# A change to a kernel

A Trainium2 kernel in raw Bass. Each change is traced through the code before it is run; then its result is given, and at the end why.

## The inputs

The reference program's inputs, by name, type and shape:

~~~text
L0_attn_x: float32 [4, 1024, 512]
L0_attn_qkv_w: float32 [1536, 512]
L0_attn_qkv_norm_w: float32 [512]
L0_attn_proj_w: float32 [512, 512]
L0_attn_proj_norm_w: float32 [512]
L0_attn_norm_w: float32 [512]
L0_attn_s: float32 [16]
L0_ffn_w_gate: float32 [2048, 512]
L0_ffn_w_up: float32 [2048, 512]
L0_ffn_w_down: float32 [512, 2048]
~~~

## The kernel

This version passes the check below. Parts that the changes do not touch are left out, as marked.

~~~python
import numpy as np
import concourse.bass as bass
from concourse import mybir
F32, F16, U32, I32 = mybir.dt.float32, mybir.dt.float16, mybir.dt.uint32, mybir.dt.int32
ALU = mybir.AluOpType
ACT = mybir.ActivationFunctionType
AX = mybir.AxisListType
P = 128
D = 512
KT = D // P
HEADS, HD = 16, 32
HPG = P // HD
GROUPS = HEADS // HPG
BATCH, SEQ = 4, 1024
TOK = BATCH * SEQ
BLK = 512
TPB = BLK // P
BPB = SEQ // BLK
NBLK = TOK // BLK
HALF = 2 * P
HID = 2048
HT = HID // P
NQ = 4
HPQ = HT // NQ
STEPS = 2 * GROUPS
SMALL = 280
LN_EPS, RMS_EPS, OUT_EPS = 1e-5, float(np.finfo(np.float32).eps), 1e-6
MAGIC = 1.5 * 2.0 ** 23
LEAST = 1e-12
X_SCALE = 2.0 ** 10
H_SCALE = 2.0 ** 9
QKV_SCALE = 2.0 ** -4
SCORE_SCALE = 2.0 ** -20
QL_SCALE = 2.0 ** -24
OUT_UNIT = 2.0 ** 32
class Count:
    def __init__(self, nc, name, per, before=0):
        self.sem, self.per, self.before = nc.alloc_semaphore(name), per, before
    def at(self, blk, k):
        if isinstance(blk, int):
            return self.before + self.per * blk + k
        return blk * self.per + (self.before + k)
def attention(fill, inner, head):
    f = lambda n: [x for x in (next(fill, None) for _ in range(n)) if x]
    seq = [("Q", 0), ("K", 0), ("V", 0), ("V", 1)] + f(head)
    for s in range(STEPS):
        after, last = s == GROUPS, s + 1 == STEPS
        a, b, c, d, n = inner(s)
        seq += [("SC", s, 0)] + f(a) + [("KT", s)] + [("NR", 0)] * after + [("ST", 0)] * last + f(b)
        seq += [("KV", s), ("O", s, 0)] + [("XN", 0)] * last + [("SC", s, 1)]
        if not last:
            seq += [("Q", s + 1), ("K", s + 1)]
        seq += [("ZT", 0)] * after + f(c) + [("PJ", 0), ("ZT", 1)] * after + f(d) + [("O", s, 1)]
        seq += [("PJ", 1)] * after
        if s + 1 == GROUPS:
            seq += [("V", 2), ("NA", 0), ("V", 3), ("NA", 1)]
        seq += f(n)
    seq += [("TX", 0), ("TX", 1), ("NA", 2), *f(1), ("NA", 3), *f(1), ("NR", 1), ("TH", 0), ("TH", 1), *f(1),
            ("ZT", 2), ("ST", 1), *f(1), ("PJ", 2), ("ZT", 3), ("XN", 1), *f(1), ("TX", 2), ("TX", 3), ("PJ", 3), *f(1),
            ("TH", 2), ("TH", 3)]
    return seq + list(fill)
DVE_KINDS = ("Q", "K", "V", "KT", "KV", "SC", "O", "ZT", "PJ", "D", "TX", "TH", "NA", "NR", "ST", "XN", "U", "WA", "WT", "RD",
             "HX", "FT", "QN", "SS", "SO", "HD", "WN")
def halves_late(seq):
    out, kept = [], []
    def needs(it, low):
        if it[0] == "U" or low[0] == "SL" and it[0] == "SC" or low == ("SL", *it[1:]):
            return True
        return low[0] == "UL" and it[0] == "D" and low[1] < HPQ * (it[1] + 1)
    for it in seq:
        for low in [x for x in kept if needs(it, x)]:
            out.append(low)
            kept.remove(low)
        out.append(it)
        if it[0] in DVE_KINDS and it[0] + str(it[-1]) != "O0":
            out, kept = out + kept, []
        kept += {"U": [("UL", it[1])], "SC": [("SL", *it[1:])]}.get(it[0], [])
    return out + kept
TILES = [[(kind, h) for h in range(HPQ * q, HPQ * (q + 1)) for kind in ("G", "U")] for q in range(NQ)]
DOWN = [[("D", q, c) for c in range(TPB)] for q in range(NQ)]
def mix(q):
    return [x for n in range(TPB) for x in (*TILES[q][2 * n:2 * n + 2], DOWN[q - 1][n])]
def schedule():
    last = STEPS - 1
    return halves_late(attention(iter(TILES[0] + mix(1) + mix(2) + TILES[3] + DOWN[2] + DOWN[3]),
                                 lambda s: (1, 1, 1, 1, int(s < last)), 2))
def first_schedule():
    quarters = lambda kind, n: [(kind, n, i) for i in range(4)]
    hidden = lambda n: [(kind, n, i) for i in range(4) for kind in ("WH", "WC")]
    at = {
        ("G", 0): [("EL", 0), ("S4", 0), *quarters("WA", 0), ("N4", 0), ("SA", 0), ("WT", 0), ("FX", 0), ("FX", 1),
                   *quarters("WA", 1), ("FX", 2), ("FX", 3), ("EM", 0), ("MS", 0), ("WT", 1), *hidden(0), ("WL", 2),
                   *hidden(1), ("WL", 3), ("SA", 1)],
        ("U", 0): [("QN", 0)],
        ("G", 1): [("SA", 2)],
        ("U", 1): [("SA", 3), *quarters("WA", 2), ("SS", 0)],
        ("G", 2): [("WT", 2), ("SO", 0), *quarters("WA", 3)],
        ("U", 2): [*hidden(2), ("RD", 0), ("WL", 4)],
        ("G", 3): [("WT", 3), ("UM", 0), ("RD", 1)],
        ("U", 3): [*hidden(3), ("UM", 1), ("WL", 5), ("RD", 2)],
        ("G", 4): [("HX", 0), ("HX", 1), ("RD", 3)],
        ("U", 4): [("HX", 2), ("HX", 3), *quarters("WA", 4)],
        ("G", 5): [("FT", 0), ("FT", 1), ("SA", 4)],
        ("U", 5): [("FT", 2), ("FT", 3)],
        ("G", 6): [("WT", 4), *hidden(4)[:2], ("SO", 1)],
        ("U", 6): [*hidden(4)[2:4], ("RD", 4), ("HD", 0), ("WN", 0)],
        ("G", 7): [*hidden(4)[4:6], *quarters("WA", 5)],
        ("U", 7): [*hidden(4)[6:], ("WL", 6)],
    }
    rest = ("-", 0)
    later = []
    for n in range(5, len(PIECES)):
        later += [*quarters("WA", n) * (n > 5), rest, rest, ("WT", n), rest, *hidden(n), ("WL", n + 2)]
    later = iter([x for x in later if x[1] < len(PIECES)])
    fill = iter(TILES[0] + TILES[1] + DOWN[0] + TILES[2] + DOWN[1] + TILES[3] + DOWN[2] + DOWN[3])
    seq = [next(fill) for _ in range(16)]
    out = [x for it in seq for x in at.pop(it, []) + [it]]
    for it in attention(fill, lambda s: (0, 1, 1, int(s == STEPS - 1), 1), 0):
        out.append(it)
        for unit in later:
            out.append(unit)
            if unit[0] not in ("WH", "WL"):
                break
    out = halves_late([it for it in out if it != rest])
    assert not at, at
    for q in range(NQ):
        for kind, it in (("gate", ("G", HPQ * q)), ("up", ("U", HPQ * q)), ("down", ("D", q, 0))):
            assert out.index(("WC", PIECES.index((kind, q)), 3)) < out.index(it), (kind, q)
    return out
PIECES = [("gate", 0), ("up", 0), ("gate", 1), ("up", 1), ("down", 0), ("gate", 2), ("up", 2), ("down", 1),
          ("gate", 3), ("up", 3), ("down", 2), ("down", 3)]
SEQUENCE = schedule()
SEQUENCE_0 = first_schedule()
POOL_TERNARY = 2
DVE_PIECES = 2
FIRST_HEADS = 3
FIRST = {"TX": "FX", "TH": "FT"}
N_SHARED = 4
def y_adds(blk):
    return [it for it in (SEQUENCE_0 if isinstance(blk, int) else SEQUENCE) if it[0] in ("D", "PJ")]
def pooled(blk):
    kinds = ("V", "Q", "K", "KT", "KV", "ZT", "PJ", "TX", "TH", "D", "FX", "FT", "WT", "SO")
    return [it for it in (SEQUENCE_0 if isinstance(blk, int) else SEQUENCE) if it[0] in kinds]
assert len(pooled(None)) % N_SHARED == 0
assert pooled(0)[-N_SHARED:] == pooled(None)[-N_SHARED:] and y_adds(0)[-N_SHARED:] == y_adds(None)[-N_SHARED:]
def build(nc, x, qkv_t, proj_t, gate_t, up_t, down_t, qn_w, on_w, pn_w, s_row, s_part, out):
    def sb(name, shape, dt):
        return nc.alloc_sbuf_tensor(name, shape, dt)
    wg = [sb(f"wg_{n}", [P, KT, HID], F16) for n in ("hi", "lo")]
    wu = [sb(f"wu_{n}", [P, KT, HID], F16) for n in ("hi", "lo")]
    wd = [sb(f"wd_{n}", [P, HT, D], F16) for n in ("hi", "lo")]
    wq = sb("wq", [P, KT, 3 * D], F16)
    wp = sb("wp", [P, KT, D], F16)
    stage = sb("stage", [P, 2, 4, 512], F32)
    arena = sb("arena", [P, 8192], F32)
    gated = [[arena[:, 2048 * b + 1024 * n:2048 * b + 1024 * (n + 1)].bitcast(F16)
              .rearrange("p (t n) -> p t n", t=HPQ) for n in range(2)] for b in range(2)]
    y = arena[:, 4096:6144].rearrange("p (c n) -> p c n", c=TPB)
    o = arena[:, 6144:7168].rearrange("p (c n) -> p c n", c=2)
    osq = arena[:, 7168:7680]
    z = [arena[:, 7680 + 256 * n:7936 + 256 * n].bitcast(F16).rearrange("p (k t) -> p k t", k=KT)
         for n in range(2)]
    xt = [sb(f"xt_{n}", [P, KT, BLK], F16) for n in ("hi", "lo")]
    ht = [sb(f"ht_{n}", [P, KT, BLK], F16) for n in ("hi", "lo")]
    xin = sb("xin", [P, 2, D], F32)
    v = [sb(f"v_{n}", [P, 2, D], F16) for n in ("hi", "lo")]
    q_parts = sb("q_parts", [P, 2, HALF], F16)
    k_parts = sb("k_parts", [P, 2, HALF], F16)
    q_stack, k_stack = (sb(n, [3 * HD, HPG, HALF], F16) for n in ("q_stack", "k_stack"))
    ql = sb("ql", [P, 2, HALF], F32)
    kl = sb("kl", [P, HALF], F32)
    kt = [k_parts[:, n, :] for n in range(2)]
    kvm = kl[:, :].rearrange("p (c t) -> p c t", c=2)
    state = sb("state", [P, 2, GROUPS, P], F32)
    state1 = sb("state1", [P, P], F32)
    sm = sb("sm", [P, HPG, P], F32)
    smp = [sb(f"sm_{n}", [P, HPG, P], F16) for n in ("hi", "lo")]
    sg = sb("sg", [P, BLK], F32)
    ramp_diff, ramp, ramp_back = sm[:, 2, :], sm[:, 3, :], sm[:, 0, :]
    first = kl[:, :]
    st6_0 = first[:, 0:24].rearrange("p (c n) -> p c n", c=TPB)
    mv_0 = first[:, 24:32].rearrange("p (c n) -> p c n", c=TPB)
    var_0 = first[:, 32:44].rearrange("p (a c) -> p a c", a=3)
    rs_0 = first[:, 44:52].rearrange("p (a c) -> p a c", a=2)
    mhalf_0 = first[:, 52:60]
    x_late = wd[0][:, 3 * HPQ:4 * HPQ, :].rearrange("p i n -> p (i n)").bitcast(F32).rearrange("p (c n) -> p c n", c=2)
    mask = sb("mask", [P, HEADS, P], F32)
    lam_q = sb("lam_q", [P, GROUPS, P], F32)
    lam_k = sb("lam_k", [P, GROUPS, P], F32)
    diag = sb("diag", [P, P], F32)
    qn_b = sb("qn_b", [P, D], F32)
    on2_b = sb("on2_b", [P, D], F32)
    op_b = sb("op_b", [P, D], F32)
    ident = sb("ident", [P, P], F32)
    small, used = sb("small", [P, SMALL], F32), [0]
    def table(*shape):
        start = used[0]
        used[0] += int(np.prod(shape))
        assert used[0] <= SMALL
        flat = small[:, start:used[0]]
        return flat if len(shape) == 1 else flat.rearrange("p (a b) -> p a b", a=shape[0])
    sr = table(HEADS)
    sp = table(GROUPS)
    head = table(4, HEADS)
    part = table(6, GROUPS)
    pm = table(16)
    pm4 = table(4)
    am = table(16)
    p2 = table(16)
    ip = table(16)
    ws = table(16)
    sgate = table(NQ)
    cu = table(NQ)
    cd = table(NQ)
    keep = table(2, NBLK)
    beta = table(16)
    st6 = table(2, 6)
    idle = table(1)
    mv = table(2, 2)
    var_ab = table(3, 2)
    rs = table(2, 2)
    mhalf = table(4)
    nrm = table(5, 2)
    banks = [nc.alloc_psum_tensor(f"bank{n}", [P, 512], F32) for n in range(8)]
    b_gate, b_up, b_sc, b_o = banks[0], banks[1], banks[2], banks[3]
    shared = banks[4:8]
    def bank_of(it, blk):
        order = pooled(blk)
        key = (FIRST[it[0]], it[1]) if ahead(blk) and it[0] in FIRST else it
        return shared[(order.index(key) - len(order)) % N_SHARED]
    def ahead(blk):
        return isinstance(blk, int) and blk < 0
    C = lambda name, per, before=0: Count(nc, name, per, before)
    pe = {k: C("pe_" + k, n, b) for k, n, b in (
        ("V", 4, 0), ("Q", 8, 0), ("K", 8, 0), ("KT", 8, 0), ("KV", 8, 0), ("SC", 16, 0), ("O", 16, 0),
        ("ZT", 4, 1), ("PJ", 4, 0), ("TX", 4, 4), ("TH", 4, 4), ("G", 16, 0), ("U", 16, 0), ("D", 16, 0))}
    ac = {k: C("act_" + k, n, b) for k, n, b in (
        ("V", 4, 0), ("Q", 8, 0), ("K", 8, 0), ("KT", 8, 0), ("SM", 16, 0), ("SQ", 4, 0), ("Z", 4, 0),
        ("TX", 4, 4), ("TH", 4, 4), ("SILU", 16, 1), ("GH", 16, 0))}
    ve = {k: C("dve_" + k, n, b) for k, n, b in (
        ("V", 4, 0), ("Q", 8, 1), ("K", 8, 1), ("KT", 8, 1), ("KVM", 8, 1), ("S1", 8, 0), ("S2", 8, 0),
        ("SM", 16, 1), ("SL", 16, 0), ("OUT", 8, 1), ("SUM", 4, 1), ("U", 2, 0), ("ZN", 4, 0), ("Z", 4, 1),
        ("Y", 20, 21), ("XN", 4, 4), ("H", 4, 4), ("TX", 4, 4), ("TH", 4, 4), ("VAR", 2, 0),
        ("GT", 16, 1), ("GL", 16, 1), ("CHAIN", 12, 0), ("KEEP", 1, 0), ("QL", 8, 0), ("KL", 8, 0))}
    po = {k: C("pool_" + k, n, b) for k, n, b in (("RS", 2, 0), ("R", 2, 0))}
    ld_x = [C(f"ld_x{n}", 32) for n in range(2)]
    ld_y, st_y = C("ld_y", 16), C("st_y", 64, 16)
    stacked = {k: C("stacked_" + k, 3 * 16 * STEPS) for k in ("Q", "K")}
    def sem(name):
        return nc.alloc_semaphore(name)
    ld_qn, ld_on, ld_first = sem("ld_qn"), sem("ld_on"), [sem(f"ld_first{c}") for c in range(TPB)]
    ld_tab, ld_proj = sem("ld_tab"), sem("ld_proj")
    ld_qkv = [sem(f"ld_qkv{n}") for n in range(KT)]
    ld_piece = [sem(f"ld_piece{n}") for n in range(2)]
    s_ident, s_pool, s_arg, s_exp, s_mask, s_tab = (sem(n) for n in (
        "ident", "pool_chain", "exponents", "exp", "masked", "tables"))
    s_pro, s_sum, s_tern, s_red, s_scale, s_whi, s_ones, s_abs, s_clip = (sem(n) for n in (
        "pro_chain", "beta_sum", "ternary", "piece_max", "piece_scale", "piece_hi",
        "beta_total", "beta_part", "clipped"))
    s_inverse, s_tern_pool, s_total = sem("beta_inverse"), sem("ternary_pool"), sem("beta_read")
    s_spread, s_allmax = sem("piece_max_spread"), sem("piece_max_read")
    s_var0, s_rs0 = sem("first_variance"), sem("first_scale")
    s_wlo = {"dve": sem("piece_lo_dve"), "pool": sem("piece_lo_pool")}
    dram = {"gate": gate_t, "up": up_t, "down": down_t}
    def slot(n):
        return stage[:, n % 2, :, :]
    def piece_parts(n, i):
        kind, q = PIECES[n]
        if kind == "down":
            return [w[:, HPQ * q + i, :] for w in wd]
        h = HPQ * q + i
        return [w[:, :, P * h:P * (h + 1)] for w in (wg if kind == "gate" else wu)]
    def piece_raw(n, i):
        return slot(n)[:, i, :] if PIECES[n][0] == "down" else slot(n)[:, :, P * i:P * (i + 1)]
    def cut(n, quarters=4):
        if n < DVE_PIECES:
            return s_wlo["dve"], 4 * n + quarters
        return s_wlo["pool"], 4 * (n - DVE_PIECES) + quarters
    def raw(c):
        if c < KT:
            w = wd[1 - c // 2][:, :, :].rearrange("p i n -> p (i n)").bitcast(F32)
            return w[:, 3 * D * (c % 2):3 * D * (c % 2 + 1)], wq[:, c, :]
        return arena[:, 6144:8192], wp[:, :, :].rearrange("p k n -> p (k n)")
    def x_tile(blk, c):
        return x_late[:, c % 2, :] if ahead(blk) and c >= 2 else xin[:, c % 2, :]
    def shared_free(it, blk):
        order = pooled(blk)
        key = (FIRST[it[0]], it[1]) if ahead(blk) and it[0] in FIRST else it
        n = order.index(key)
        wrapped = n < N_SHARED
        if wrapped and isinstance(blk, int):
            return None
        other = order[n - N_SHARED]
        kind, k = other[0], other[1] + 1
        if kind == "WT":
            return s_allmax, k
        if kind == "SO":
            return s_total, k
        if kind in ("FX", "FT"):
            cnt = ve["TX" if kind == "FX" else "TH"]
            return cnt.sem, cnt.at(-1, k)
        if kind in ("D", "PJ"):
            cnt, k = ve["Y"], y_adds(blk).index(other) + 1
        else:
            cnt = ve[{"ZT": "Z", "KV": "KVM"}.get(kind, kind)]
        return cnt.sem, cnt.at(blk, k - (cnt.per if wrapped else 0))
    def tensor_item(e, it, blk):
        kind = it[0]
        if kind in ("V", "Q", "K", "KT", "KV", "ZT", "PJ", "TX", "TH", "D"):
            free = shared_free(it, blk)
            if free:
                e.wait_ge(*free)
            bank = bank_of(it, blk)
        def products(dst, lhs, rhs, start=True, stop=True):
            for n, (a, b) in enumerate(zip(lhs, rhs)):
                last = e.matmul(dst, a, b, start=start and n == 0, stop=stop and n == len(lhs) - 1)
            return last
        if kind == "V":
            c = it[1]
            if c == 0 and isinstance(blk, int):
                e.wait_ge(s_tern, POOL_TERNARY)
                e.wait_ge(s_tern_pool, KT - POOL_TERNARY)
# ... lines 323 to 326 left out
        elif kind in ("Q", "K"):
            s = it[1]
            a, j = divmod(s, GROUPS)
            if (kind, s) == ("Q", 0) and isinstance(blk, int):
                e.wait_ge(s_tern, POOL_TERNARY)
                e.wait_ge(s_tern_pool, KT - POOL_TERNARY)
# ... lines 333 to 363 left out
        elif kind == "O":
# ... lines 365 to 374 left out
            for h in range(HPG):
                f = slice(P * j + HD * h, P * j + HD * (h + 1))
                last = products(b_o[:, P * c + HD * h:P * c + HD * (h + 1)],
                                [smp[0][:, h, :], smp[0][:, h, :], smp[1][:, h, :]],
                                [v[n][:, c, f] for n in (0, 1, 0)], start=False, stop=h == HPG - 1)
# ... lines 380 to 386 left out
        elif kind == "PJ":
            c = it[1]
            if c == 0 and isinstance(blk, int):
                e.wait_ge(s_tern_pool, KT + 1 - POOL_TERNARY)
            e.wait_ge(ve["Z"].sem, ve["Z"].at(blk, c + 1))
# ... lines 392 to 400 left out
        elif kind in ("G", "U"):
            h = it[1]
            if (kind, h) == ("G", 0):
                e.wait_ge(ve["TX"].sem, ve["TX"].at(blk, 0))
            if isinstance(blk, int):
                e.wait_ge(*cut(PIECES.index(("gate" if kind == "G" else "up", h // HPQ)), h % HPQ + 1))
            t = slice(P * h, P * (h + 1))
# ... lines 408 to 411 left out
        elif kind == "D":
            _, q, c = it
            e.wait_ge(ve["GL"].sem, ve["GL"].at(blk, HPQ * (q + 1)))
            if c == 0 and isinstance(blk, int):
                e.wait_ge(*cut(PIECES.index(("down", q))))
            g, t = gated[q % 2], slice(P * c, P * (c + 1))
            products(bank[:, :], [g[n][:, i, t] for i in range(HPQ) for n in (0, 0, 1)],
                     [wd[n][:, HPQ * q + i, :] for i in range(HPQ) for n in (0, 1, 0)]).then_inc(pe["D"].sem, 1)
    def scalar_item(e, it, blk):
# ... lines 421 to 424 left out
        elif kind in ("Q", "K"):
            parts = q_parts if kind == "Q" else k_parts
            e.wait_ge(pe[kind].sem, pe[kind].at(blk, it[1] + 1))
            if it[1] or not isinstance(blk, int):
                e.wait_ge(stacked[kind].sem, stacked[kind].at(blk, 48 * it[1]))
            e.activation(parts[:, 0, :], bank_of(it, blk)[:, 0:HALF], ACT.Copy, scale=QKV_SCALE).then_inc(ac[kind].sem, 1)
# ... lines 431 to 457 left out
            e.wait_ge(pe["G"].sem, pe["G"].at(blk, h + 1))
# ... lines 459 to 466 left out
    def vector_item(e, it, blk):
        kind = it[0]
        def lo(dst, src, scale, hi, ready, k):
            e.wait_ge(ready.sem, ready.at(blk, k))
            if scale == 1.0:
                return e.tensor_tensor(dst, src, hi, ALU.subtract)
            return e.scalar_tensor_tensor(out=dst, in0=src, scalar=scale, in1=hi, op0=ALU.mult, op1=ALU.subtract)
        def link(ins):
            chain[0] += 1
            ins.then_inc(ve["CHAIN"].sem, 1)
            e.wait_ge(ve["CHAIN"].sem, ve["CHAIN"].at(blk, chain[0]))
# ... lines 478 to 524 left out
        elif kind == "O":
# ... lines 526 to 530 left out
            e.wait_ge(pe["ZT"].sem, pe["ZT"].at(blk, 2 * a))
            if s == 0 and isinstance(blk, int):
                e.wait_ge(s_tern_pool, KT + 1 - POOL_TERNARY)
            e.tensor_tensor(o[:, :, P * j:P * (j + 1)].rearrange("p c (h d) -> p c h d", h=HPG),
                            b_o[:, 0:HALF].rearrange("p (c h d) -> p c h d", c=2, h=HPG),
                            head[:, 3, HPG * j:HPG * (j + 1)].unsqueeze(1).unsqueeze(3).to_broadcast([P, 2, HPG, HD]),
                            ALU.mult).then_inc(ve["OUT"].sem, 1)
        elif kind == "NA":
# ... lines 539 to 548 left out
                                   op0=ALU.mult, op1=ALU.add).then_inc(ve["U"].sem, 1)
# ... lines 550 to 604 left out
            e.wait_ge(pe["U"].sem, pe["U"].at(blk, h + 1))
# ... lines 606 to 613 left out
    def pool_item(e, it, blk):
        if it[0] == "ST":
            e.wait_ge(ve["VAR"].sem, ve["VAR"].at(blk, it[1] + 1))
            e.tensor_tensor(rs[:, :, :], var_ab[:, 0:2, :], mhalf[:, :].rearrange("p (a b) -> p a b", a=2), ALU.pow)\
                .then_inc(po["RS"].sem, 1)
        elif it[0] == "NR":
            e.wait_ge(ve["U"].sem, ve["U"].at(blk, it[1] + 1))
            e.tensor_tensor(nrm[:, 4, :], nrm[:, 3, :], mhalf[:, 0:2], ALU.pow).then_inc(po["R"].sem, 1)
    def rows(start, n):
        return slice(start, start + n) if isinstance(start, int) else bass.ds(start, n)
    def stack_item(e, it, blk):
        kind, s = it
        parts, stack, hi_at, lo_at = ((q_parts, q_stack, (0, 2), 1) if kind == "Q" else (k_parts, k_stack, (0, 1), 2))
        e.wait_ge(ac[kind].sem, ac[kind].at(blk, s + 1))
        for g in hi_at:
            e.dma_start(stack[HD * g:HD * (g + 1), :, :], parts[:, 0, :]).then_inc(stacked[kind].sem, 16)
        e.wait_ge(ve[kind + "L"].sem, ve[kind + "L"].at(blk, s + 1))
        e.dma_start(stack[HD * lo_at:HD * (lo_at + 1), :, :], parts[:, 1, :]).then_inc(stacked[kind].sem, 16)
    def load_x(e, blk, row, c):
        if ahead(blk):
            e.dma_start(x_tile(blk, c), x[rows(row + P * c, P), :]).then_inc(ld_first[c], 16)
            return
        e.wait_ge(pe["TH"].sem, pe["TH"].at(blk, c - 1))
        e.dma_start(xin[:, c % 2, :], x[rows(row + P * c, P), :]).then_inc(ld_x[c % 2].sem, 16)
    def blocks(e, body):
        body(0)
        with e.Fori(1, NBLK) as blk:
            body(blk)
    with nc.Block() as block:
        @block.sync
        def _(e):
# ... lines 645 to 647 left out
            def load_piece(n):
                kind, q = PIECES[n]
                if n >= 2:
                    e.wait_ge(*cut(n - 2))
                e.dma_start(slot(n), dram[kind][q, :, :, :]).then_inc(ld_piece[n % 2], 16)
# ... lines 653 to 661 left out
            def body(blk):
                row = (blk + 1) % NBLK * BLK
                adds = y_adds(blk)
                for it in SEQUENCE_0 if isinstance(blk, int) else SEQUENCE:
                    if it == ("V", 0):
                        e.wait_ge(st_y.sem, st_y.at(blk, 0))
# ... lines 668 to 685 left out
        def _(e):
            done = [0]
            def link(ins):
                done[0] += 1
                ins.then_inc(s_pool, 1)
                e.wait_ge(s_pool, done[0])
            e.memset(ident[:, :], 0.0).then_inc(s_ident, 1)
            e.wait_ge(s_ident, 1)
            e.affine_select(out=ident[:, :], in_=ident[:, :], compare_op=ALU.not_equal, fill=1.0, base=0,
                            pattern=[[-1, P]], channel_multiplier=1).then_inc(s_ident, 1)
            e.memset(mhalf[:, :], -0.5)
# ... lines 697 to 709 left out
            def mask_exponent(h):
                return e.tensor_scalar(mask[:, h, :], ramp_diff, head[:, 0, h:h + 1], head[:, 1, h:h + 1],
                                       ALU.mult, ALU.add)
            for h in range(FIRST_HEADS):
                mask_exponent(h)
            def first_item(it):
                kind, n = it[:2]
                if kind == "S4":
# ... lines 718 to 724 left out
                    for m in range(NBLK):
                        bound = 0.0 if m % BPB == 0 else float(np.finfo(np.float32).max)
                        e.memset(keep[:, 0, m:m + 1], -bound)
                        e.memset(keep[:, 1, m:m + 1], bound)
                elif kind == "RD" and n >= POOL_TERNARY:
                    w = raw(n)[0]
                    e.wait_ge(s_inverse, 1 if n < KT else 2)
# ... lines 732 to 734 left out
                elif kind == "MS":
                    e.wait_ge(s_exp, 2)
                    e.affine_select(out=mask[:, :, :], in_=mask[:, :, :], compare_op=ALU.is_ge, fill=0.0, base=0,
                                    pattern=[[0, HEADS], [1, P]], channel_multiplier=-1).then_inc(s_mask, 1)
                    e.tensor_scalar(lam_q[:, :, :], lam_q[:, :, :], QL_SCALE, 1.0, ALU.mult, ALU.mult)
# ... lines 740 to 747 left out
            def body(blk):
                for it in SEQUENCE_0 if isinstance(blk, int) else SEQUENCE:
                    first_item(it)
                    pool_item(e, it, blk)
            blocks(e, body)
        @block.scalar
        def _(e):
# ... lines 755 to 793 left out
            def body(blk):
                for it in SEQUENCE_0 if isinstance(blk, int) else SEQUENCE:
                    first_item(it)
                    scalar_item(e, it, blk)
            blocks(e, body)
        @block.tensor
        def _(e):
# ... lines 801 to 820 left out
            def body(blk):
                for it in SEQUENCE_0 if isinstance(blk, int) else SEQUENCE:
                    if it[0] in ("FX", "FT", "WT", "SO"):
                        first_item(it)
                    else:
                        tensor_item(e, it, blk)
            blocks(e, body)
        @block.vector
        def _(e):
            done = [0]
            def link(ins):
                done[0] += 1
                ins.then_inc(s_pro, 1)
                e.wait_ge(s_pro, done[0])
# ... lines 835 to 837 left out
            e.tensor_copy(diag[:, :].rearrange("p (h d) -> p h d", h=HPG),
                          pm4[:, :].unsqueeze(2).to_broadcast([P, HPG, HD]))
            for name in ("Q", "K", "KT", "KVM", "SM", "OUT", "SUM", "Z", "Y", "GT", "GL"):
                e.sem_inc(ve[name].sem, ve[name].before)
            def power(a, b):
                link(e.tensor_scalar(am[:, a:b], am[:, a:b], LEAST, None, ALU.max))
                link(e.tensor_scalar(p2[:, a:b].bitcast(U32), am[:, a:b].bitcast(U32), 0x7F800000, None, ALU.bitwise_and))
                link(e.reciprocal(ip[:, a:b], p2[:, a:b]))
            def first_item(it):
# ... lines 847 to 882 left out
                elif kind == "SO":
# ... lines 884 to 887 left out
                    e.reciprocal(beta[:, 4 + n:5 + n], beta[:, 2 + n:3 + n]).then_inc(s_inverse, 1)
                elif kind == "RD" and n < POOL_TERNARY:
                    w = raw(n)[0]
                    e.wait_ge(s_inverse, 1)
                    link(e.tensor_scalar(w, w, beta[:, 4:5], MAGIC, ALU.mult, ALU.add))
                    e.tensor_scalar(w, w, MAGIC + 1.0, MAGIC - 1.0, ALU.min, ALU.max).then_inc(s_clip, 1)
                elif kind == "HD":
                    link(e.tensor_scalar(beta[:, 6:7], beta[:, 2:3], p2[:, 12:13], 1.0 / H_SCALE, ALU.mult, ALU.mult))
                    link(e.tensor_scalar(beta[:, 7:8], beta[:, 6:7], beta[:, 6:7], OUT_UNIT * HD ** -0.5,
                                         ALU.mult, ALU.mult))
                    e.wait_ge(s_exp, 2)
                    link(e.tensor_scalar(head[:, 3, :], head[:, 2, :], beta[:, 6:7], beta[:, 7:8], ALU.mult, ALU.mult))
                    e.wait_ge(s_tab, 1)
                elif kind == "WN":
                    e.wait_ge(ld_on, 32)
                    link(e.tensor_reduce(am[:, 13:14], op_b[:, :], axis=AX.X, op=ALU.max, apply_absolute_value=True))
# ... lines 904 to 907 left out
                    link(e.tensor_scalar(beta[:, 8:9], beta[:, 3:4], p2[:, 13:14], 1.0 / H_SCALE, ALU.mult, ALU.mult))
                elif kind == "WA":
                    i = it[2]
                    e.wait_ge(ld_piece[n % 2], 16 * (n // 2 + 1))
# ... lines 912 to 938 left out
            def body(blk):
                chain[0] = 0
                if not isinstance(blk, int):
                    e.wait_ge(ve["S2"].sem, ve["S2"].at(blk, 0))
                    e.tensor_scalar(state[:, 0, :, :].rearrange("p j n -> p (j n)"),
# ... lines 944 to 946 left out
                    e.wait_ge(ve["KEEP"].sem, ve["KEEP"].at(blk, 0))
                for it in SEQUENCE_0 if isinstance(blk, int) else SEQUENCE:
                    first_item(it)
                    vector_item(e, it, blk)
                assert chain[0] == ve["CHAIN"].per
            blocks(e, body)
def kernel(L0_attn_x, L0_attn_qkv_w, L0_attn_qkv_norm_w, L0_attn_proj_w, L0_attn_proj_norm_w,
# ... lines 954 to 956 left out
    def a(t):
        return np.asarray(t)
    by_dim = a(L0_attn_qkv_w).reshape(3, GROUPS, HPG, HD, D)
    qkv = np.concatenate([by_dim[:2].transpose(0, 1, 3, 2, 4).reshape(2 * D, D), by_dim[2].reshape(D, D)])
    hidden = lambda w: a(w).T.reshape(KT, P, NQ, HID // NQ).transpose(2, 1, 0, 3)
    arrays = {
        "x": a(L0_attn_x).reshape(TOK, D),
        "qkv_t": qkv.T.reshape(KT, P, 3 * D).transpose(1, 0, 2).reshape(P, KT * 3 * D),
        "proj_t": a(L0_attn_proj_w).T.reshape(KT, P, D).transpose(1, 0, 2).reshape(P, KT * D),
        "gate_t": hidden(L0_ffn_w_gate),
        "up_t": hidden(L0_ffn_w_up),
        "down_t": a(L0_ffn_w_down).T.reshape(NQ, HPQ, P, D).transpose(0, 2, 1, 3),
        "qn_w": a(L0_attn_qkv_norm_w), "on_w": a(L0_attn_norm_w), "pn_w": a(L0_attn_proj_norm_w),
        "s_row": a(L0_attn_s),
        "s_part": np.tile(a(L0_attn_s).reshape(GROUPS, HPG).T, (HD, 1)),
# ... lines 972 to 974 left out
    aps = [nc.dram_tensor(n, t.shape, mybir.dt.from_np(t.dtype), kind="ExternalInput").ap() for n, t in arrays.items()]
    out = nc.dram_tensor("out", (TOK, D), F32, kind="ExternalOutput").ap()
# ... lines 977 to 980 left out
~~~

## The check

Each version is built for the chip and then run in the instruction-level simulator with its race detector on. The run must end, and the outputs must be finite and agree with the reference within bounds. A version can fail by a data race, a semaphore race, a deadlock, NaN or inf, wrong values, a read of memory that it has not written, or a refusal by the build. The simulator fills memory that was never written with NaN and refuses most reads of bytes that still belong to an earlier tile.

## Change 1, to the kernel above

~~~diff
--- before.py
+++ after.py
@@ -103,8 +103,8 @@
         ("G", 5): [("FT", 0), ("FT", 1), ("SA", 4)],
         ("U", 5): [("FT", 2), ("FT", 3)],
         ("G", 6): [("WT", 4), *hidden(4)[:2], ("SO", 1)],
-        ("U", 6): [*hidden(4)[2:4], ("RD", 4), ("HD", 0), ("WN", 0)],
-        ("G", 7): [*hidden(4)[4:6], *quarters("WA", 5)],
+        ("U", 6): [*hidden(4)[2:4], ("RD", 4), ("HD", 0), *quarters("WA", 5)],
+        ("G", 7): [*hidden(4)[4:6], ("WN", 0)],
         ("U", 7): [*hidden(4)[6:], ("WL", 6)],
     }
     rest = ("-", 0)
@@ -113,10 +113,12 @@
         later += [*quarters("WA", n) * (n > 5), rest, rest, ("WT", n), rest, *hidden(n), ("WL", n + 2)]
     later = iter([x for x in later if x[1] < len(PIECES)])
     fill = iter(TILES[0] + TILES[1] + DOWN[0] + TILES[2] + DOWN[1] + TILES[3] + DOWN[2] + DOWN[3])
-    seq = [next(fill) for _ in range(16)]
+    seq = [next(fill) for _ in range(14)]
     out = [x for it in seq for x in at.pop(it, []) + [it]]
-    for it in attention(fill, lambda s: (0, 1, 1, int(s == STEPS - 1), 1), 0):
-        out.append(it)
+    for it in attention(fill, lambda s: (0, 1, 1, int(s == STEPS - 1), 1), 2):
+        out += at.pop(it, []) + [it]
+        if ("U", 7) in at or it == ("U", 7):
+            continue
         for unit in later:
             out.append(unit)
             if unit[0] not in ("WH", "WL"):
~~~

### Trace

1. Hunks in order.
 - `at`: `*quarters("WA", 5)` moves from `("G", 7)` to `("U", 6)`, and `("WN", 0)` moves the other way. Touched, among others: `am`, `p2`, `beta`, `op_b`, stage slot 1, `ld_piece[1]`, `s_pro`.
 - `seq` takes 14 fill items instead of 16.
 - `attention(..., 2)` gets a head of two, and `at` is popped inside the loop. No `later` unit is issued until after `("U", 7)`. This touches the order of `pooled(0)`, hence the four shared banks.

2. Resulting order. Fourteen items are G0, U0 ... G6, U6. `attention` then yields Q0, K0, V0, V1, G7, U7, SC(0,0), and so on. `f(head)` is evaluated before any step's fill, so the remaining 32 fills (D0 first) keep their places. G7 and U7 are popped in the loop, so `assert not at` holds. Old order had G7, U7 before Q0.

3. Do the weight pieces still meet the asserts? One unit slot follows each item from SC(0,0) on. Piece 5 uses rest, rest, WT, rest, four WH/WC pairs: its last WC is unit 8. Pieces 6 to 11 take 12 units each: 20, 32, 44, 56, 68, 80. `WL` joins the next unit.

4. A step s<3 yields SC, KT, F, KV, O, SC, Q, K, F, O, F: 11 items, fills at 3, 9, 11. Fills 1 to 4 are D0. G8 is fill 5, item 11+9=20, needing unit 8. U8 is fill 6, item 22, preceded by 21 units and needing unit 20. That holds with one unit over.

5. Later deadlines. Three steps give 33 items and s=3 gives 15, so 48. D(1,0) is fill 13 at item 52, needing 32. Step 4 has 16 items, so 64; G12 is item 73 (needs 44), U12 item 75 (needs 56). D(2,0) is fill 25 at item 98, past 68, and also past 80 for D3. All asserts hold and every unit is placed.

6. Shared banks. The order near the change is FT2, FT3, WT4, SO1, Q0, K0, V0, V1, KT0. Q0 waits FT2's count 3 (`at(-1, 3)` = 4-4+3), K0 waits 4, V0 waits `s_allmax` 5, V1 waits `s_total` 2. Bank and wait both come from the same list, four apart, so the wait names the bank's previous user. The tail of `pooled(0)` is unchanged, as is `y_adds`.

7. Could Q0 to V1 now wait on something placed at G7 or U7? Their printed waits are `s_tern` and `s_tern_pool` at 2, from RD0 to RD3, the last at G4. `RD 4` and `HD` stay at U6. WN yields `beta[:, 8:9]` from `op_b`; no printed line of Q, K or V reads it. The body of WN and its readers are partly left out.

8. WA5 earlier: it waits `ld_piece[1]` >= 16*(5//2+1) = 48. `WL 5` at U3 loads that piece after `cut(3)`, pool count 8, produced by piece 3's WC just before. Nothing there waits on U6. WT4 is at G6, ahead of WA5 in the vector order as before. Load 7 waits for piece 5's cut, so 48 has one meaning.

9. Is there a cycle through `WL 6`? It waits `cut(4)`, pool count 12, from WC(4,3). The scalar WH(4,2) and WH(4,3) now come after the scalar part of V1. V1 on TensorE needs earlier releases only. The pool list has no Q, K or V work. Every dependence points backwards in the common sequence; it closes.

10. `halves_late`: U6 then Q0 gives U6, Q0, UL6, the shape U7, Q0, UL7 had. U7 then SC(0,0) gives U7, SC, UL7, a shape that `schedule()` also forms from head 2, as U0, SC, UL0. UL6 precedes U7. The `needs` test for D still forces UL7 before D(0,0).

11. Aliases. `first` lies in `kl`, used by S4 and N4 at G0 and by HX, last at U4, before K0. Piece 4 writes `wd` rows 0 to 3, over `raw`, after RD3; its first two quarters remain before Q0. `raw(4)` in arena 6144:8192 is guarded by the `s_tern_pool` wait in O. `HD` precedes O, which reads `head[:, 3]`.

12. Weighing. No printed line yields a fault. The riskiest points are U8, one unit from its assert (closed by 20 against 21), and WN after V1, where `beta[:, 8:9]` has no printed early reader. The forecast is a pass, with the hidden WN and sync lines as the remaining doubt.

Verdict before the run: it passes the check (chance of passing: 86 in 100).

### Result

The version passed the check. It also gave the right result on a Trainium2 chip.

## Why change 1 passed

A near version failed with a data race:

~~~text
RaceCondition: Single-core race (core 0)
WRITE(stage) without proper synchronization with prior op READ(stage) which is Pool instruction #79, but this WRITE is only synchronized with Pool instructions through #78. The current op is SDMA packets on HWDGE queue of SP (qSPDynamicHW) engines 0,1,2,3,4,5,6,7,8,9,10,11,12,13,14,15 (#27 on engine 0).
Prior Instruction I-492 :  PL TensorTensor wait:S[piece_hi]>=20 out=[dt.float16@wd_lo_set+1536:[[8192, 128], [1, 512]]] in=[dt.float32@stage_set+1536:[[4096, 128], [1, 512]], dt.float16@wd_hi_set+1536:[[8192, 128], [1, 512]]] op=AluOpType.subtract  update:S[piece_lo_pool]++1
[cut]
~~~

From that version to this one:

~~~diff
--- before.py
+++ after.py
@@ -118,4 +118,6 @@
     for it in attention(fill, lambda s: (0, 1, 1, int(s == STEPS - 1), 1), 2):
         out += at.pop(it, []) + [it]
+        if ("U", 7) in at or it == ("U", 7):
+            continue
         for unit in later:
             out.append(unit)
~~~

The easiest thing to break was the meaning of a count. `WL 6` refills slot 0 after `cut(4)`, which is `s_wlo["pool"]` >= 4*(4-2)+4 = 12. That means "piece 4 is fully read" only if the twelfth Pool low half is WC(4,3). The change moves G7 and U7, which carry `hidden(4)[4:6]`, `hidden(4)[6:]` and `("WL", 6)`, into the loop that also issues piece 5. The lines `if ("U", 7) in at or it == ("U", 7): continue` hold the rest of piece 5, from WT5 on, back until SC(0,0); its WA quarters come earlier, at U6.

The near version lacks them. There Q0, K0, V0 and V1 consume rest, rest, WT5, rest, and G7 is followed by WH and WC(5,0). Pool order becomes eight low halves of pieces 2 and 3, WC(4,0) to WC(4,2), WC(5,0) as twelfth, then WC(4,3). The count of 12 no longer covers WC(4,3).

The message fits exactly. The Pool read #79 is at `stage_set+1536` with output `wd_lo_set+1536`, which is row 3 of piece 4, waiting `piece_hi` >= 20. The unordered SP write is likely the load of `WL 6`, which the message does not name. The count comes from the code, the missing order from the message.

The trace in hindsight. The forecast was right. Step 3 came nearest: it starts the units at SC(0,0), which keeps the WC items of piece 5 behind those of piece 4. Step 9 computed the 12 but tested it only for a cycle, never for which increment is twelfth, so the real risk was not closed by argument. Step 10 is false where it says the test for D "still forces UL7 before D(0,0)": for D(0,0) the bound is `HPQ * (0 + 1)` = 4 and 7 is not below it; the flush after SC(0,0) places UL7. The other counts recompute, including U8 at item 22 with 21 units before it against 20. Steps 7 and 11 rested partly on left-out lines for `WN` and the guards; the pass settles `WN` for the simulator, and the right result on the chip agrees.

To carry over. When scheduled items that increment one shared counting semaphore move into a loop that also emits the next piece's increments, check that each waited count is still reached by the last increment of the piece it stands for, not only that no cycle forms.
